# A change to a kernel

A Trainium2 kernel in raw Bass. Each change is traced through the code before it is run; then its result is given, and at the end why.

## The inputs

From the reference program:

~~~python
kernel_name = 'mk_recurrent_d1_jaxref_r4_ec16e7'
~~~

The reference program's inputs, by name, type and shape:

~~~text
L0_attn_x: float32 [8, 512, 512]
L0_attn_Wq: float32 [512, 512]
L0_attn_Wk: float32 [512, 128]
L0_attn_Wv: float32 [512, 128]
L0_attn_Wo: float32 [512, 512]
L0_attn_head_scales: float32 [8]
L0_ffn_gate_w: float32 [8, 512]
L0_ffn_W: float32 [512, 512]
L0_ffn_atoms: float32 [64, 4096]
L0_ffn_expert_atom_weights: float32 [8, 64]
L0_ffn_importance: float32 [8, 4096]
L0_ffn_mask_idx: int32 [4096]
~~~

## The kernel

This version passes the check below. Parts that the changes do not touch are left out, as marked.

~~~python
from contextlib import ExitStack
import concourse.bass as bass
from concourse import mybir
F32 = mybir.dt.float32
F32R = mybir.dt.float32r
BF16 = mybir.dt.bfloat16
I32 = mybir.dt.int32
U32 = mybir.dt.uint32
ALU = mybir.AluOpType
ACT = mybir.ActivationFunctionType
AX = mybir.AxisListType.X
P = 128
# ... lines 13 to 20 left out
E, A, NS = 8, 64, 4096
NSC = NS // P
TOPK = 2
NJ = TOPK * B * T // P + E
# ... lines 25 to 32 left out
NG = B * H
# ... lines 34 to 40 left out
def tile_at(g, r):
    for i in range(NI):
        n = batch_at(g, r + 2 * i)
        if n is not None:
# ... lines 45 to 48 left out
def _step_uses(g):
    uses = []
    for v, r in ((0, R_K0), (1, R_K1)):
        n = batch_at(g, r)
        if n is not None:
            uses += [("kh", n, v), ("kl", n, v)]
    n = batch_at(g, R_GEO)
    if n is not None:
        uses += [("tk", n), ("tq", n)]
    if route_at(g) is not None:
        uses += [("route", route_at(g))]
    t = tile_at(g, R_XT)
    if t is not None:
# ... lines 62 to 64 left out
    if t is not None:
        uses += [("pa", t)]
    t = tile_at(g, R_PB)
    if t is not None:
        uses += [("pb", t)]
    n = batch_at(g, R_MAX)
    if n is not None:
        uses += [("mm", n)]
    return uses
def route_at(g):
    return g // H if g >= 0 and g % H == 1 else None
# ... lines 76 to 83 left out
def build(nc, x, Wq, Wk, Wv, Wo, head_scales, gate_w, ffn_W, atoms, expert_atom_weights, importance,
# ... lines 85 to 89 left out
    upd_d = nc.dram_tensor("upd_d", (C * C + P, E), F32, kind="Internal").ap()
    x_f = x.rearrange("b t c -> (b t) c")
    out_f = out.rearrange("b t c -> (b t) c")
    with ExitStack() as ctx:
        def sem(name):
            return ctx.enter_context(nc.semaphore(name))
        def psum(name, shape, dt=F32):
            return ctx.enter_context(nc.psum_tensor(name, shape, dt))
        def keep(name, shape, dt=F32):
# ... lines 99 to 102 left out
        before = keep("before", [P, P], BF16)
# ... lines 104 to 121 left out
        UPD = keep("UPD", [P, NSC, E])
        DSTI = keep("DSTI", [P, NSC], I32)
        whole = ExitStack()
# ... lines 125 to 134 left out
        SIG = DP[:, 3 * NS:3 * NS + NSC * E]
# ... lines 136 to 159 left out
        idx_col = pb("idx_col", [P, NSC], I32)
        ibits = pb("ibits", [P, 2, NSC], I32)
        fcol = pb("fcol", [P, 4, NSC])
        idx_t = pb("idx_t", [NSC, 2, P], I32)
        UPR = pb("UPR", [P, NSC, 3, E], BF16)
# ... lines 165 to 190 left out
        TIX = rb("TIX", [P, 1], I32)
# ... lines 192 to 243 left out
        scv = [sb(f"scv{k}", [P, E]) for k in range(2)]
# ... lines 245 to 247 left out
        PL = cmpj[0:NJ].rearrange("j n e -> j (n e)")[:, 0:2 * P].rearrange("j (p e) -> j p e", e=2)
        TLI = keep("TLI", [P, NJ], I32)
        GL = keep("GL", [P, NJ])
        GI = [keep(f"GI{k}", [P, 1], I32) for k in range(4)]
        GG = [keep(f"GG{k}", [P, 1]) for k in range(2)]
        XG = [stage[k // 2][:].rearrange("p r e -> p (r e)")[:, k % 2 * C:(k % 2 + 1) * C] for k in range(4)]
        YG = [stage[2][:].rearrange("p r e -> p (r e)")[:, k * C:(k + 1) * C] for k in range(2)]
        XGTH = [keep(f"XGTH{k}", [P, NC, P], F32R) for k in range(2)]
        XGTL = [keep(f"XGTL{k}", [P, NC, P], F32R) for k in range(2)]
        experts = ExitStack()
        DPH = experts.enter_context(nc.sbuf_tensor("DPH", [P, NC * E * C], F32R))
        DPHv = DPH[:].rearrange("p (c e r) -> p c e r", c=NC, e=E)
        experts.close()
        WOR = AOL
        WOH = keep("WOH", [P, NC, C], F32R)
        WOL = keep("WOL", [P, NC, C], F32R)
        FI = [[keep(f"FI{k}{m}", [P, 1], I32) for m in range(TOPK)] for k in range(FS)]
        FY = [[keep(f"FY{k}{m}", [P, C]) for m in range(TOPK)] for k in range(FS)]
        FX = [keep(f"FX{k}", [P, C]) for k in range(FS)]
        FA = [keep(f"FA{k}", [P, C]) for k in range(FS)]
        FATH = [keep(f"FATH{k}", [P, NC, P], F32R) for k in range(2)]
        FATL = [keep(f"FATL{k}", [P, NC, P], F32R) for k in range(2)]
        FO = [keep(f"FO{k}", [P, C]) for k in range(FS)]
        early_in = sem("early_in")
        consts_in = sem("consts_in")
        late_in = sem("late_in")
        passed = sem("passed")
        weights_in = sem("weights_in")
        zero_made = sem("zero_made")
        zeroed = sem("zeroed")
        pre = {n: sem("pre_" + n) for n in ("pe", "act", "dve", "pool")}
        fills = sem("fills")
        x_in = [sem(f"x_in{k}") for k in range(2)]
        xn_out = [sem(f"xn_out{k}") for k in range(2)]
        ao_out = [sem(f"ao_out{k}") for k in range(2)]
        work_full = [sem(f"work_full{k}") for k in range(2)]
        work_free = [sem(f"work_free{k}") for k in range(2)]
        stats_made = sem("stats_made")
        bst_made = sem("bst_made")
        mv_made = sem("mv_made")
        rstd_made = sem("rstd_made")
        xn_made = sem("xn_made")
        xh_made = sem("xh_made")
        rope_parts = sem("rope_parts")
        top_made = sem("top_made")
        qk_made = sem("qk_made")
        khi_made = sem("khi_made")
        klo_made = sem("klo_made")
        qhi_made = sem("qhi_made")
        qlo_made = sem("qlo_made")
        geo_a = sem("geo_a")
        geo_cols = sem("geo_cols")
        kr_made = sem("kr_made")
        cum_made = sem("cum_made")
        qn_made = sem("qn_made")
        nmg_made = sem("nmg_made")
        kg_made = sem("kg_made")
        sc_full = sem("sc_full")
        gs_full = sem("gs_full")
        nm_made = sem("nm_made")
        l_made = sem("l_made")
        rl_made = sem("rl_made")
        rr_made = sem("rr_made")
        c_made = sem("c_made")
        ct_full = sem("ct_full")
        ct_made = sem("ct_made")
        o_full = sem("o_full")
        ao_made = sem("ao_made")
        sc_slot = sem("sc_slot")
        scattered = sem("scattered")
        routing = sem("routing")
        route_cs = sem("route_cs")
        oh_made = sem("oh_made")
        gate_in = sem("gate_in")
        gate_out = sem("gate_out")
        places = sem("places")
        prow_made = sem("prow_made")
        tix_made = sem("tix_made")
        posi_made = sem("posi_made")
        pl_rows = sem("pl_rows")
        pairs_out = sem("pairs_out")
        pairs_in = sem("pairs_in")
        lists_made = sem("lists_made")
        stage_in = [sem(f"stage_in{k}") for k in range(STAGES)]
        dp_made = sem("dp_made")
        gi_made = sem("gi_made")
        xg_in = [sem(f"xg_in{k}") for k in range(4)]
        xg_read = sem("xg_read")
        xgh_made = sem("xgh_made")
        xgt_made = sem("xgt_made")
        dph_made = sem("dph_made")
        dpl_made = sem("dpl_made")
        wo_in = sem("wo_in")
        wo_made = sem("wo_made")
        fah_made = sem("fah_made")
        gg_made = sem("gg_made")
        yg_made = sem("yg_made")
        y_full = sem("y_full")
        y_out = [sem(f"y_out{k}") for k in range(2)]
        fi_made = sem("fi_made")
        fy_in = [sem(f"fy_in{k}") for k in range(FS)]
        fx_in = [sem(f"fx_in{k}") for k in range(FS)]
        fa_in = [sem(f"fa_in{k}") for k in range(FS)]
        fa_read = sem("fa_read")
        fat_made = sem("fat_made")
        s_full = sem("s_full")
        z_made = sem("z_made")
        g_made = sem("g_made")
        sg_made = sem("sg_made")
        fo_made = sem("fo_made")
        out_out = [sem(f"out_out{k}") for k in range(FS)]
        block = ctx.enter_context(nc.Block())
        def work_wait(eng, sems, name):
            eng.wait_ge(sems[WHERE[name] % 2], WHERE[name] // 2 + 1)
        def work_emptied(eng, name):
            eng.wait_ge(work_free[WHERE[name] % 2], WHERE[name] // 2 + 2)
        def wsem(name, sems):
            return sems[WHERE[name] % 2]
        def wbank(name):
            return work[WHERE[name] % 2]
        EXPS = {"s3": 1, "s2": 2, "g3": 3, "s01": 5, "g2": 6, "g01": 8}
        DVE_SLOTS, DVE_SOFTMAX, DVE_WEIGHTS, DVE_VALUES, DVE_EARLIER, DVE_PLACES = 1, 5, 11, 23, 30, 37
        ACT_SUM, ACT_AWT, ACT_WEIGHTS, ACT_SIG = 1, 2, 4, 5
        PE_SLOTS, PE_AWT, PE_GATE, PE_IMP, PE_DELTA, PE_SUM, PE_COUNT = 1, 2, 3, 4, 5, 6, 7
        FILLS = 11
        DP_ORDER = [(c, r) for c in (3, 2, 0, 1) for r in range(NC)]
        LISTS = 3
        @block.sync
        def _(sp):
            for dst, src in ((ident[:], c_ident), (eaw[:], expert_atom_weights),
                             (idx_t[:, 0, :], mask_idx.rearrange("(n p) -> n p", p=P))):
                sp.dma_start(dst, src).then_inc(early_in, 16)
            sp.dma_start(X[0][:], x_f[0:P, :]).then_inc(x_in[0], 16)
            sp.dma_start(X[1][:], x_f[P:2 * P, :]).then_inc(x_in[1], 16)
            sp.dma_start(gw[:], gate_w).then_inc(weights_in, 16)
            for dst, src in ((WQ, Wq), (WKV[:, :, 0:KC], Wk), (WKV[:, :, KC:2 * KC], Wv)):
                sp.dma_start(dst, src.rearrange("(k p) n -> p k n", p=P)).then_inc(weights_in, 16)
            for dst, src in ((idx_row, mask_idx.rearrange("(a s) -> a s", a=1).broadcast_to((P, NS))),
                             (imp_sb, importance), (at_sb, atoms), (rope[:], c_rope.rearrange("p (a i d) -> p a i d", a=2, i=NI)),
                             (rows_f[:], c_rows), (hs[:, 1, :], head_scales.rearrange("(a h) -> a h", a=1).broadcast_to((P, H))),
                             (dirs[:], c_dirs.rearrange("p (a h d) -> p a h d", a=2, h=H)), (onehot[:], c_onehot)):
                sp.dma_start(dst, src).then_inc(consts_in, 16)
            sp.dma_start(WF[:], ffn_W.rearrange("(k p) c -> p k c", p=P)).then_inc(late_in, 16)
            def traffic(t):
                row = t * P
                sp.wait_ge(xn_made, t + 1)
                sp.dma_start(xn_d[row:row + P, :], XN[t % 2][:]).then_inc(xn_out[t % 2], 16)
                if t + 2 < NT:
                    sp.dma_start(X[t % 2][:], x_f[row + 2 * P:row + 3 * P, :]).then_inc(x_in[t % 2], 16)
            def heads_out(b, half):
                src = AOL[:] if b == B - 1 else AO
                cols = slice(half * (C // 2), (half + 1) * (C // 2))
                sp.wait_ge(ao_made, b * H + (half + 1) * REP)
                sp.dma_start(ao_d[b * T:b * T + T, cols].rearrange("(i p) c -> p i c", p=P), src[:, :, cols]) \
                    .then_inc(ao_out[half], 16)
            for i in range(NI):
                traffic(i)
                if i == 0:
                    sp.wait_ge(zero_made, 1)
                    sp.dma_start(pair_d.rearrange("(p n) e -> p (n e)", p=P), zsrc[:, 0:(E * CT + E) * 2]) \
                        .then_inc(zeroed, 16)
                for m in (2 * i, 2 * i + 1):
                    sp.dma_start(upd_d[m * 32768:(m + 1) * 32768, :].rearrange("(p n) e -> p (n e)", p=P),
                                 zsrc).then_inc(zeroed, 16)
            for g in range(FIRST, NG - H):
                if g > 0 and g % H == 0:
                    heads_out(g // H - 1, 1)
                t = tile_at(g, R_NORM)
                if t is not None:
                    traffic(t)
                if g % H == 4 and g > 0:
                    heads_out(g // H, 0)
            heads_out(B - 2, 1)
            for k in range(2):
                sp.wait_ge(xn_out[k], 16 * (NT // 2 + 1))
                sp.wait_ge(x_in[k], 16 * (NT // 2))
            sp.wait_ge(rstd_made, NT)
            sp.wait_ge(scattered, 16 * NSC)
            work_wait(sp, work_full, ("qt", (B - 1) * H + 2))
            for n, (c, r) in enumerate(DP_ORDER):
                if n >= STAGES:
                    sp.wait_ge(dp_made, n - STAGES + 1)
                sp.dma_start(stage[n % STAGES][:], upd_d[c * P * C:(c + 1) * P * C, :]
                             .rearrange("(p r) e -> p r e", p=P)[:, r * P:(r + 1) * P, :]) \
                    .then_inc(stage_in[n % STAGES], 16)
            for half in range(2):
                heads_out(B - 1, half)
            for half in range(2):
                sp.wait_ge(ao_out[half], 16 * B)
            sp.dma_start(WOR[:], Wo.rearrange("(k p) n -> p k n", p=P)).then_inc(wo_in, 16)
            with sp.Fori(0, NJ // 2) as q:
                made = [sp.snap(q * 2 + (k + 3)) for k in range(2)]
                row = [sp.snap(q * (2 * P) + k * P) for k in range(2)]
                for k in range(2):
                    sp.wait_ge(yg_made, made[k])
                    sp.dma_start(y_d[bass.ds(row[k], P), :], YG[k]).then_inc(y_out[k], 16)
            sp.wait_ge(yg_made, NJ + 2)
            for k in range(FS):
                sp.dma_start(FA[k][:], ao_d[k * P:(k + 1) * P, :]).then_inc(fa_in[k], 16)
                sp.dma_start(FX[k][:], x_f[k * P:(k + 1) * P, :]).then_inc(fx_in[k], 16)
            with sp.Fori(1, NT // FS) as q:
                made = [sp.snap(q * FS + (k - FS + 1)) for k in range(FS)]
                row = [sp.snap(q * (FS * P) + k * P) for k in range(FS)]
                done = [sp.snap(q * (FS * P) + (k - FS) * P) for k in range(FS)]
                for k in range(FS):
                    sp.wait_ge(fa_read, made[k])
                    sp.dma_start(FA[k][:], ao_d[bass.ds(row[k], P), :]).then_inc(fa_in[k], 16)
                    sp.wait_ge(fo_made, made[k])
                    sp.dma_start(out_f[bass.ds(done[k], P), :], FO[k][:]).then_inc(out_out[k], 16)
                    sp.dma_start(FX[k][:], x_f[bass.ds(row[k], P), :]).then_inc(fx_in[k], 16)
            for k in range(FS):
                n = NT - FS + k
                sp.wait_ge(fo_made, n + 1)
                sp.dma_start(out_f[n * P:(n + 1) * P, :], FO[k][:]).then_inc(out_out[k], 16)
            for k in range(FS):
                sp.wait_ge(out_out[k], 16 * (NT // FS + 1))
        @block.gpsimd
        def _(pool):
            def low(n, i):
                q = QHL[n % 2]
                pool.wait_ge(khi_made, n * NI + (i + 1))
                pool.tensor_tensor(KLD[:, i, :, :, :],
                                   QK[:, i, QC:].rearrange("p (v d) -> p v d", v=KVH).unsqueeze(2)
                                   .broadcast_to((P, KVH, 2, DH)),
                                   KHD[:, i, :, :, :], op=ALU.subtract).then_inc(klo_made, 1)
                pool.wait_ge(qhi_made, n * NI + (i + 1))
                pool.tensor_tensor(q[:, i, :, 1, :], QK[:, i, 0:QC].rearrange("p (h d) -> p h d", h=H),
                                   q[:, i, :, 0, :], op=ALU.subtract).then_inc(qlo_made, 1)
            def inverse_deviation(t):
                pool.wait_ge(stats_made, t + 1)
# ... lines 478 to 483 stand in the diff
                pool.sem_inc(passed, 1)
# ... lines 485 to 491 stand in the diff
                    work_emptied(pool, ("tk", n))
                if g >= 2:
                    pool.wait_ge(gs_full, (g - 1) * 3)
                pool.tensor_scalar(KG[g % 2][0:24, :], KRX[n % 2][0:24, :], onehot[0:24, h:h + 1], None, ALU.mult) \
                    .then_inc(kg_made, 1)
            pool.memset(CTS[:], 0.0).then_inc(zero_made, 1)
            pool.memset(maskN[:], 0.0).then_inc(pre["pool"], 1)
            pool.memset(before[:], 1.0).then_inc(pre["pool"], 1)
            pool.wait_ge(pre["pool"], 2)
            pool.affine_select(out=maskN[:], in_=maskN[:], compare_op=ALU.is_ge, fill=NEG, base=0,
                               pattern=[[-1, P]], channel_multiplier=1).then_inc(fills, 1)
            pool.affine_select(out=before[:], in_=before[:], compare_op=ALU.is_gt, fill=0.0, base=0,
                               pattern=[[1, P]], channel_multiplier=-1).then_inc(fills, 1)
            for dst, value in ((ones_row[:], 1.0), (mhalf[:], -0.5), (TQ[:], 0.0), (TK[:], 0.0),
                               (QG[0][:].bitcast(F32), 0.0), (QG[1][:].bitcast(F32), 0.0),
                               (KG[0][:].bitcast(F32), 0.0), (KG[1][:].bitcast(F32), 0.0),
                               (CMX[:], 0.0)):
                pool.memset(dst, value).then_inc(fills, 1)
            pool.wait_ge(fills, FILLS)
            pool.sem_inc(z_made, FS)
            pool.sem_inc(xg_read, 4)
            for t in range(NI):
                inverse_deviation(t)
            for i in range(NI):
                low(0, i)
            one_head_rows(0)
            one_head_rows(1)
            inverse_deviation(NI)
            pool.wait_ge(zeroed, 16 * 9)
            pool.wait_ge(pre["dve"], DVE_PLACES)
            for c in range(NI):
                scatter(c)
            def scatter_pairs(b):
                pool.wait_ge(prow_made, b + 1)
                pool.sem_inc(passed, 1)
                for i in range(NI):
                    for m in range(TOPK):
                        pool.indirect_dma_start(
                            out=pair_d, out_offset=bass.IndirectOffsetOnAxis(ap=posb[:, b % 2, i, m:m + 1], axis=0),
                            in_=prow[:, b % 2, i, m, :], in_offset=None).then_inc(pairs_out, 16)
            for g in range(FIRST, NG):
                t = tile_at(g - 1, R_LEAD)
                if t is not None:
                    low(t // NI, t % NI)
                if 0 <= g < NG - 2:
                    one_head_rows(g + 2)
                t = tile_at(g, R_NORM)
                if t is not None and t + 1 < NT:
                    inverse_deviation(t + 1)
                if 0 <= g < NG - H and g % 2 == 0:
                    scatter(NI + g // 2)
                if g >= 0 and g % H == 3:
                    scatter_pairs(g // H)
            pool.wait_ge(tix_made, 1)
            pool.wait_ge(lists_made, 1)
            pool.wait_ge(pairs_out, 16 * TOPK * NT)
            pool.indirect_dma_start(
                out=PL.rearrange("j p e -> j (p e)"), out_offset=None, in_=pair_d.rearrange("(j p) e -> j (p e)", p=P),
                in_offset=bass.IndirectOffsetOnAxis(ap=TIX[0:NJ, 0:1], axis=0)).then_inc(pairs_in, 16)
            pool.wait_ge(dp_made, NC * NC)
            pool.wait_ge(l_made, NG * 8)
            pool.wait_ge(ao_made, B * H)
            pool.wait_ge(lists_made, LISTS)
            with pool.Fori(0, NJ // 4) as q:
                for k in range(4):
# ... lines 557 to 560 left out
                    pool.indirect_dma_start(
                        out=XG[k], out_offset=None, in_=xn_d,
                        in_offset=bass.IndirectOffsetOnAxis(ap=GI[k][:, 0:1], axis=0)).then_inc(xg_in[k], 16)
# ... lines 564 to 566 left out
            with pool.Fori(0, NT // FS) as q:
                for k in range(FS):
# ... lines 569 to 573 left out
                    for m in range(TOPK):
                        pool.indirect_dma_start(
                            out=FY[k][m][:], out_offset=None, in_=y_d,
                            in_offset=bass.IndirectOffsetOnAxis(ap=FI[k][m][:, 0:1], axis=0)).then_inc(fy_in[k], 16)
        @block.tensor
        def _(pe):
# ... lines 580 to 702 left out
            def step(g):
                ahead, now, behind = 0 <= g < NG - 1, g >= 0, g > 0
                if ahead:
                    scores(g + 1, "s3")
                if behind:
                    values(g - 1, 3)
                if ahead:
                    scores(g + 1, "s2")
                    rank_one(g + 1, "g3")
                if behind:
                    values(g - 1, 2)
                if ahead:
                    scores(g + 1, "s01")
                if now:
                    weight_rows(g, 0)
                if behind:
                    values(g - 1, 1)
                    values(g - 1, 0)
                if ahead:
                    rank_one(g + 1, "g2")
                if now:
                    weight_rows(g, 1)
                for v, r in ((0, R_K0), (1, R_K1)):
                    n = batch_at(g, r)
                    if n is not None:
                        k_rows(n, v)
                n = batch_at(g, R_GEO)
                if n is not None:
                    geo_rows(n)
                if route_at(g) is not None:
                    route_counts(route_at(g))
                t = tile_at(g, R_XT)
                if t is not None:
                    transpose_x(t)
                if ahead:
# ... lines 738 to 740 left out
                if now:
                    weight_rows(g, 2)
                if t is not None:
                    project_q(t)
                t = tile_at(g, R_PB)
                if t is not None:
                    project_rest(t)
                n = batch_at(g, R_MAX)
                if n is not None:
# ... lines 750 to 752 left out
            tr(SG[2][:, 0:NSC], idx_t[:, 1, :].bitcast(F32), NSC).then_inc(pre["pe"], 1)
# ... lines 754 to 767 left out
            for n in range(NSC):
                last = pe.transpose(SG[0][:, n * E:(n + 1) * E], imp_sb[:, n * P:(n + 1) * P], ident[A:A + E, A:A + E])
            last.then_inc(pre["pe"], 1)
            for n in range(NSC):
# ... lines 772 to 778 left out
            for n in range(NSC):
                m, o = n // (NSC // 2), n % (NSC // 2) * 3 * E
# ... lines 781 to 788 left out
            for n in range(NSC):
# ... lines 790 to 876 left out
            for k in range(FS):
                if k + 1 < FS:
                    out_rows(NT // FS - 1, k + 1)
                out_project(NT // FS - 1, k)
        @block.scalar
        def _(act):
            act.sem_inc(xgt_made, 2)
            def x_columns(t):
                name = ("xt", t)
                work_wait(act, work_full, name)
                act.activation(XTH[t % 2][:].rearrange("p c t -> p (c t)"), wbank(name)[:], ACT.Copy) \
                    .then_inc(xh_made, 1)
            def take_q(t):
                name = ("pa", t)
                if t >= 2:
                    act.wait_ge(qk_made, t - 1)
                work_wait(act, work_full, name)
                act.activation(QR[t % 2][:, 0:QC], wbank(name)[:, 0:QC], ACT.Copy).then_inc(wsem(name, work_free), 1)
            def take_rest(t):
                name, n, i = ("pb", t), t // NI, t % NI
                work_wait(act, work_full, name)
                src = wbank(name)
                act.activation(QR[t % 2][:, QC:QC + KC], src[:, 0:KC], ACT.Copy)
                act.activation(V[:, n % 3, i, :, :], src[:, KC:2 * KC].rearrange("p (v d) -> p v d", v=KVH), ACT.Copy)
                act.activation(LG[:, n % 2, i, :], src[:, 2 * KC:2 * KC + E], ACT.Copy) \
                    .then_inc(wsem(name, work_free), 1)
            def gate_exponential(n):
                act.wait_ge(gate_in, n + 1)
                act.activation(gd[:, 1, :], gd[:, 0, :], ACT.Exp).then_inc(gate_out, 1)
            def leading(n, i):
                act.wait_ge(qk_made, n * NI + (i + 1))
                act.activation(KHD[:, i, :, :, :].bitcast(F32R),
                               QK[:, i, QC:].rearrange("p (v d) -> p v d", v=KVH).unsqueeze(2)
                               .broadcast_to((P, KVH, 2, DH)), ACT.Copy).then_inc(khi_made, 1)
                act.activation(QHL[n % 2][:, i, :, 0, :].bitcast(F32R),
                               QK[:, i, 0:QC].rearrange("p (h d) -> p h d", h=H), ACT.Copy).then_inc(qhi_made, 1)
            def rows(name, dst, n):
                work_wait(act, work_full, name)
                return act.activation(dst, wbank(name)[0:n, :], ACT.Copy) \
                    .then_inc(wsem(name, work_free), 1)
            def geo_copies(n):
                rows(("tk", n), KRX[n % 2][:], 80)
                rows(("tq", n), QG[n % 2][0:24, :], 24)
            def k_copies(n, v):
                rows(("kh", n, v), K1[:, v, :], P)
                rows(("kl", n, v), K2[:, v, :], P)
            def exp_scores(g, i):
                act.wait_ge(nm_made, g * NI + {3: 1, 2: 2, 1: 4, 0: 4}[i])
                bank, at_ = {3: (0, 0), 2: (1, 0), 1: (0, 0), 0: (0, 2 * P)}[i]
                w = P * (i + 1)
                act.activation(PT[g % 2][:, OFF[i]:OFF[i] + w], SG[bank][:, at_:at_ + w], ACT.Exp,
                               bias=NM[:, g % 2, i:i + 1], accum_out=LS[:, g % 2, 0, i:i + 1]).then_inc(l_made, 1)
            def exp_rank_one(g, i):
                n, h = g // H, g % H
                if i == NI - 1 and h == 0:
                    act.wait_ge(nmg_made, n + 1)
                act.wait_ge(gs_full, g * 3 + {3: 1, 2: 2, 1: 3, 0: 3}[i])
                bank, at_ = {3: (2, 0), 2: (1, 0), 1: (2, 0), 0: (2, 2 * P)}[i]
                w = P * (i + 1)
                act.activation(GT[:, g % 2, OFF[i]:OFF[i] + w], SG[bank][:, at_:at_ + w], ACT.Exp,
                               bias=NMG[:, n % 2, i, h:h + 1], accum_out=LS[:, g % 2, 1, i:i + 1]).then_inc(l_made, 1)
            def take_weights(g, k):
                u = g * 3 + k
                at_, w = ((OFF[3], 512), (OFF[2], 384), (OFF[1], 384))[k]
                act.wait_ge(ct_full, u + 1)
# ... lines 942 to 959 stand in the diff
                    exp_rank_one(g + 1, 2)
                if now:
                    take_weights(g, 1)
                for v, r in ((0, R_K0), (1, R_K1)):
                    n = batch_at(g, r)
                    if n is not None:
                        k_copies(n, v)
                n = batch_at(g, R_GEO)
                if n is not None:
                    geo_copies(n)
                t = tile_at(g, R_XT)
                if t is not None:
                    x_columns(t)
                if ahead:
                    exp_rank_one(g + 1, 1)
                    exp_rank_one(g + 1, 0)
                if 0 <= g < NG - 2:
                    rows(("qt", g + 2), QT[g % 2][:], P)
                if now:
                    take_weights(g, 2)
                t = tile_at(g, R_LEAD)
                if t is not None:
                    leading(t // NI, t % NI)
                n = batch_at(g, R_CHOICES)
                if n is not None:
                    gate_exponential(n)
            act.wait_ge(pre["dve"], DVE_SOFTMAX - 2)
            act.activation(eaw[:], eaw[:], ACT.Exp, bias=est[:, 1:2], accum_out=est[:, 2:3]).then_inc(pre["act"], 1)
            act.wait_ge(pre["pe"], PE_AWT)
            act.activation(awT[:], SG[0][0:A, 0:E], ACT.Copy).then_inc(pre["act"], 1)
            act.wait_ge(weights_in, 16 * 4)
            act.activation(WXH[:, :, 0:QC], WQ, ACT.Copy, scale=DH ** -0.5).then_inc(pre["act"], 1)
            act.activation(WXH[:, :, QC:QC + 2 * KC], WKV, ACT.Copy).then_inc(pre["act"], 1)
            x_columns(0)
            x_columns(1)
            take_q(0)
            take_rest(0)
            act.wait_ge(pre["pe"], PE_IMP)
            act.activation(SIG, SG[0][:, 0:NSC * E], ACT.Exp, scale=-1.0).then_inc(pre["act"], 1)
            x_columns(2)
            take_q(1)
            take_rest(1)
            x_columns(3)
            take_q(2)
            take_rest(2)
            act.wait_ge(pre["pe"], PE_DELTA)
            leading(0, 0)
            take_q(3)
            take_rest(3)
            leading(0, 1)
            for k in range(NC):
                work_wait(act, work_full, ("w", k))
                act.activation(WT[:, k, :], wbank(("w", k))[:], ACT.Copy) \
                    .then_inc(wsem(("w", k), work_free), 1)
            leading(0, 2)
            leading(0, 3)
            act.wait_ge(fills, FILLS)
            geo_copies(0)
            k_copies(0, 0)
            k_copies(0, 1)
            for g in range(2):
                rows(("qt", g), QT[g][:], P)
            gate_exponential(0)
            exp_scores(0, 3)
            exp_scores(0, 2)
            exp_rank_one(0, 3)
            exp_scores(0, 1)
            exp_scores(0, 0)
            exp_rank_one(0, 2)
            exp_rank_one(0, 1)
            exp_rank_one(0, 0)
# ... lines 1031 to 1051 left out
        def _(dve):
# ... lines 1053 to 1061 left out
            def stats(t):
# ... lines 1063 to 1069 left out
                dve.tensor_scalar(veps[slot][:], mv[slot][:, 1:2], EPS, None, ALU.add).then_inc(stats_made, 1)
# ... lines 1071 to 1085 left out
            def rotate(t):
# ... lines 1087 to 1103 left out
                dve.tensor_tensor(QK[:, i, :].rearrange("p (h d) -> p h d", d=DH), rt1[:], rt2[:],
                                  op=ALU.add).then_inc(qk_made, 1)
# ... lines 1106 to 1158 left out
            def combine(g, i):
                cols = slice(OFF[i], OFF[i] + P * (i + 1))
                dve.scalar_tensor_tensor(PT[g % 2][:, cols], GT[:, g % 2, cols], RR[:, g % 2, i:i + 1], PT[g % 2][:, cols],
                                         ALU.mult, ALU.add).then_inc(c_made, 1)
            def take_values(g):
                b, h = g // H, g % H
                if h % REP == 0 and 0 < b < B - 1:
                    dve.wait_ge(ao_out[h // REP], b * 16)
                dve.wait_ge(o_full, g + 1)
                dst = AOL if b == B - 1 else AO
                dve.scalar_tensor_tensor(dst[:, :, h * DH:(h + 1) * DH], O[:], hs[:, 0, h:h + 1],
                                         RL[:, g % 3, 0, :].unsqueeze(2).broadcast_to((P, NI, DH)),
                                         ALU.mult, ALU.mult).then_inc(ao_made, 1)
# ... lines 1172 to 1193 left out
            def choices(n):
# ... lines 1195 to 1203 left out
                dve.tensor_tensor(CSB[:], OHB[:, :, 0, :], OHB[:, :, 1, :], op=ALU.add).then_inc(route_cs, 1)
            def take_counts(b):
                name = ("route", b)
                work_wait(dve, work_full, name)
                dve.tensor_copy(CNT[:].rearrange("p i e -> p (i e)"), wbank(name)[:, 0:(NI + 1) * E]) \
                    .then_inc(wsem(name, work_free), 1)
            def pair_rows(b):
# ... lines 1211 to 1213 left out
                dve.tensor_tensor(PB[:], CNT[:, 0:NI, :], RB[:].unsqueeze(1).broadcast_to((P, NI, E)),
                                  op=ALU.add).then_inc(places, 1)
                dve.tensor_scalar(gd[:, 2, :], gd[:, 1, :], 1.0, None, ALU.add).then_inc(places, 1)
# ... lines 1217 to 1219 left out
                dve.tensor_tensor(RB[:], RB[:], CNT[:, NI, :], op=ALU.add).then_inc(places, 1)
# ... lines 1221 to 1228 left out
            def expert_starts():
# ... lines 1230 to 1235 left out
                route(dve.memset(ones_f[:], 1.0))
                route(dve.tensor_tensor(padc[:, 0, :], RB[:], caps, op=ALU.subtract))
                route(dve.tensor_scalar(cnti[:, 0, :], padc[:, 0, :], float(P - 1), None, ALU.add))
                route(dve.tensor_scalar(cnti[:, 1, :], cnti[:, 0, :], -P, None, ALU.bitwise_and))
                route(dve.tensor_copy(padc[:, 1, :], cnti[:, 1, :]))
                route(dve.tensor_tensor_scan(padc[:, 2, :], ones_f[:], padc[:, 1, :], 0.0, ALU.mult, ALU.add))
                route(dve.tensor_tensor(padc[:, 3, :], padc[:, 2, :], padc[:, 1, :], op=ALU.subtract))
                route(dve.tensor_tensor(padc[:, 4, :], padc[:, 3, :], caps, op=ALU.subtract))
            def tile_rows():
                p128 = rows_f[:, NJ + 2 * E + 2:NJ + 2 * E + 3]
                route(dve.tensor_scalar(ecol[:, 0, :], padc[:, 2, :], p128, None, ALU.is_le))
                route(dve.reduce_sum(ec1[:, 0:1], ecol[:, 0, :], AX))
                route(dve.tensor_scalar(ec1[:, 1:2], ec1[:, 0:1], float(E - 1), None, ALU.min))
                route(dve.tensor_scalar(ecol[:, 1, :], enum, ec1[:, 1:2], None, ALU.is_equal))
                route(dve.tensor_tensor(ecol[:, 2, :], ecol[:, 1, :], padc[:, 4, :], op=ALU.mult))
                route(dve.reduce_sum(ec1[:, 2:3], ecol[:, 2, :], AX))
                route(dve.tensor_tensor(ec1[:, 3:4], p128, ec1[:, 2:3], op=ALU.subtract))
                dve.tensor_scalar(TIX[:], ec1[:, 3:4], 1.0 / P, None, ALU.mult).then_inc(tix_made, 1)
            def tile_experts():
                route(dve.tensor_tensor(cmpj[:], rows_f[:, 0:NJ].unsqueeze(2).broadcast_to((P, NJ, E)),
                                        padc[:, 2, :].unsqueeze(1).broadcast_to((P, NJ, E)), op=ALU.is_ge))
                route(dve.reduce_sum(ejf[:], cmpj[:], AX))
                dve.tensor_scalar(eji[:], ejf[:], float(E - 1), None, ALU.min).then_inc(lists_made, 1)
            def row_choices():
                route(dve.tensor_tensor(OH[:], IX[:, :, 0:TOPK].unsqueeze(3).broadcast_to((P, NT, TOPK, E)),
                                        enum.unsqueeze(1).unsqueeze(1).broadcast_to((P, NT, TOPK, E)),
                                        op=ALU.is_equal))
            def row_offsets():
                route(dve.tensor_tensor(OH[:], OH[:], padc[:, 4, :].unsqueeze(1).unsqueeze(1)
                                        .broadcast_to((P, NT, TOPK, E)), op=ALU.mult))
                route(dve.reduce_sum(posf[:], OH[:], AX))
            def row_places():
                route(dve.tensor_tensor(posf[:], posf[:], LPOS[:], op=ALU.add))
                dve.tensor_copy(posi[:], posf[:]).then_inc(posi_made, 1)
            def piece(n):
                c, r = DP_ORDER[n]
                if n == NC:
                    for half in range(2):
                        dve.wait_ge(ao_out[half], 16 * (B - 1))
                if n == 3 * NC:
                    work_wait(dve, work_full, ("qt", NG - 1))
                dve.wait_ge(stage_in[n % STAGES], 16 * (n // STAGES + 1))
                cols = slice(r * P, (r + 1) * P)
                dve.tensor_tensor(DPv[:, c, :, cols], stage[n % STAGES][:].rearrange("p r e -> p e r"),
                                  WT[:, c, cols].unsqueeze(1).broadcast_to((P, E, P)), op=ALU.add).then_inc(dp_made, 1)
            LATE_PIECES = {1: 2, 2: 1, 3: 1, 4: 3, 5: 3, 6: 3, 7: 2}
            def heads_step(g):
                b, h = g // H, g % H
                ahead, now, behind = 0 <= g < NG - 1, g >= 0, g > 0
                if now:
                    inverse_sums(g)
                if ahead:
                    row_max(g + 1, 3)
                if now:
                    ratios(g)
                    combine(g, 3)
                if ahead:
                    row_max(g + 1, 2)
                n = batch_at(g, R_GEO)
                if n is not None:
                    geo_columns(n)
                if now:
                    combine(g, 2)
                if ahead:
                    row_max(g + 1, 1)
                    row_max(g + 1, 0)
# ... lines 1302 to 1320 stand in the diff
                if n is not None:
                    geo_extremes(n)
                n = batch_at(g, R_MAX)
                if n is not None:
                    choose(n)
                    geo_maxima(n)
                n = batch_at(g, R_CHOICES)
                if n is not None:
                    choices(n)
                if b == B - 1:
                    if h == 3:
                        expert_starts()
                        tile_rows()
                        tile_experts()
                    done = sum(LATE_PIECES.get(m, 0) for m in range(h))
                    for m in range(LATE_PIECES.get(h, 0)):
                        piece(done + m)
            dve.wait_ge(early_in, 16 * 3)
            step(dve.tensor_copy(idx_t[:, 1, :].bitcast(F32), idx_t[:, 0, :]))
            step(dve.reduce_max(est[:, 0:1], eaw[:], AX))
            step(dve.tensor_scalar(est[:, 1:2], est[:, 0:1], -1.0, None, ALU.mult))
            dve.wait_ge(pre["act"], ACT_SUM)
            step(dve.reciprocal(est[:, 3:4], est[:, 2:3]))
            step(dve.tensor_scalar(eaw[:], eaw[:], est[:, 3:4], None, ALU.mult))
            assert count[0] == DVE_SOFTMAX
            dve.wait_ge(pre["pe"], PE_SLOTS)
            step(dve.tensor_copy(idx_col[:], SG[2][:, 0:NSC]))
            stats(0)
            normalise(0)
            dve.wait_ge(pre["act"], ACT_WEIGHTS)
            step(dve.scalar_tensor_tensor(WXL[:, :, 0:QC], WQ, DH ** -0.5, WXH[:, :, 0:QC].bitcast(F32),
                                          ALU.mult, ALU.subtract))
            step(dve.tensor_tensor(WXL[:, :, QC:QC + 2 * KC], WKV, WXH[:, :, QC:QC + 2 * KC].bitcast(F32),
                                   op=ALU.subtract))
            dve.wait_ge(pre["pe"], PE_GATE)
            gate_t = SG[2][:, 64:64 + NC * E].rearrange("p (k e) -> p k e", k=NC)
            step(dve.tensor_copy(WXH[:, :, WCOLS - E:WCOLS], gate_t))
            step(dve.tensor_tensor(WXL[:, :, WCOLS - E:WCOLS], gate_t, WXH[:, :, WCOLS - E:WCOLS].bitcast(F32),
                                   op=ALU.subtract))
            step(dve.tensor_copy(identb[:], ident[:]))
            assert count[0] == DVE_WEIGHTS
            low_x(0)
            normalise(1)
            low_x(1)
            dve.wait_ge(consts_in, 16 * 8)
            step(dve.tensor_scalar(hs[:, 0, :], hs[:, 1, :], -1.0, 1.0, ALU.mult, ALU.add))
            step(dve.tensor_scalar(hs[:, 0, :], hs[:, 0, :], 1e-30, None, ALU.add))
            step(dve.reciprocal(hs[:, 2, :], hs[:, 0, :]))
            step(dve.tensor_tensor(hs[:, 2, :], hs[:, 2, :], hs[:, 1, :], op=ALU.mult))
            step(dve.tensor_tensor(EQ.rearrange("p (n s) -> p n s", n=NSC),
                                   idx_row.rearrange("p (n s) -> p n s", n=NSC),
                                   idx_col[:].unsqueeze(2).broadcast_to((P, NSC, P)), op=ALU.is_equal))
            normalise(2)
            dve.wait_ge(pre["act"], ACT_SIG)
            step(dve.tensor_scalar(SIG, SIG, 1.0, None, ALU.add))
            step(dve.reciprocal(SIG, SIG))
            dve.wait_ge(pre["pe"], PE_DELTA)
            step(dve.tensor_tensor(UPD[:].rearrange("p n e -> p (n e)"), SG[1][:, 0:NSC * E], SIG, op=ALU.mult))
            rest = SIG.rearrange("p (n e) -> p n e", e=E)
            step(dve.tensor_copy(UPR[:, :, 0, :], UPD[:]))
            step(dve.tensor_tensor(rest, UPD[:], UPR[:, :, 0, :], op=ALU.subtract))
            step(dve.tensor_copy(UPR[:, :, 1, :], rest))
            step(dve.tensor_tensor(UPR[:, :, 2, :], rest, UPR[:, :, 1, :], op=ALU.subtract))
            assert count[0] == DVE_VALUES
            low_x(2)
# ... lines 1386 to 1389 left out
            for m in range(2):
                sums = SG[m][:, 0:NSC // 2 * 3 * E].rearrange("p (n a e) -> p n a e", a=3, e=E)
                half = UPD[:, m * (NSC // 2):(m + 1) * (NSC // 2), :]
                step(dve.tensor_copy(half, sums[:, :, 0, :]))
                step(dve.tensor_tensor(half, half, sums[:, :, 1, :], op=ALU.add))
                step(dve.tensor_tensor(half, half, sums[:, :, 2, :], op=ALU.add))
            step(dve.tensor_tensor(EQB.rearrange("p (n s) -> p n s", n=NSC), EQ.rearrange("p (n s) -> p n s", n=NSC),
                                   before[:].unsqueeze(1).broadcast_to((P, NSC, P)), op=ALU.mult))
# ... lines 1398 to 1403 left out
            step(dve.tensor_tensor(fcol[:, 0, :], ibits[:, 0, :], ibits[:, 1, :], op=ALU.add))
            step(dve.tensor_scalar(fcol[:, 2, :], fcol[:, 0, :], -1.0, rows_f[:, NJ + E + 1:NJ + E + 2],
                                   ALU.mult, ALU.add))
            dve.wait_ge(pre["pe"], PE_COUNT)
            step(dve.scalar_tensor_tensor(fcol[:, 3, :], SG[1][:, 0:NSC], 1.0, fcol[:, 2, :], ALU.min, ALU.mult))
            step(dve.tensor_tensor(fcol[:, 0, :], fcol[:, 0, :], fcol[:, 3, :], op=ALU.add))
            step(dve.tensor_copy(DSTI[:], fcol[:, 0, :]))
            assert count[0] == DVE_PLACES
            step(dve.tensor_scalar(tokn[:], rows_f[:, 0:NT], rows_f[:, NJ + E:NJ + E + 1], None, ALU.add))
# ... lines 1413 to 1424 left out
            take_values(NG - 1)
# ... lines 1426 to 1468 left out
            def mixed(q, k):
# ... lines 1470 to 1477 left out
                dve.tensor_tensor(FO[k][:], FY[k][0][:], FY[k][1][:], op=ALU.add).then_inc(z_made, 1)
            def finished(q, k):
# ... lines 1480 to 1484 left out
                dve.tensor_tensor(FO[k][:], FO[k][:], FX[k][:], op=ALU.add).then_inc(fo_made, 1)
# ... lines 1486 to 1535 left out
~~~

## The check

Each version is built for the chip and then run in the instruction-level simulator with its race detector on. The run must end, and the outputs must be finite and agree with the reference within bounds. A version can fail by a data race, a semaphore race, a deadlock, NaN or inf, wrong values, a read of memory that it has not written, or a refusal by the build. The simulator fills memory that was never written with NaN and refuses most reads of bytes that still belong to an earlier tile.

## Change 1, to the kernel above

~~~diff
--- before.py
+++ after.py
@@ -478,6 +478,8 @@
                 pool.tensor_tensor(rstd[t % 2][:], veps[t % 2][:], mhalf[:], op=ALU.pow).then_inc(rstd_made, 1)
             def scatter(c):
                 idx, val = DSTI[:, c:c + 1], UPD[:, c, :]
+                if c >= 1:
+                    pool.wait_ge(scattered, 16 * c)
                 pool.tensor_copy(sci[c % 2][:], idx).then_inc(sc_slot, 1)
                 pool.tensor_copy(scv[c % 2][:], val).then_inc(sc_slot, 1)
                 pool.wait_ge(sc_slot, 2 * (c + 1))
@@ -485,7 +487,6 @@
                 pool.indirect_dma_start(
                     out=upd_d, out_offset=bass.IndirectOffsetOnAxis(ap=sci[c % 2][:, 0:1], axis=0),
                     in_=scv[c % 2][:], in_offset=None, compute_op=ALU.add).then_inc(scattered, 16)
-                pool.wait_ge(scattered, 16 * (c + 1))
             def one_head_rows(g):
                 n, h = g // H, g % H
                 if h == 0:
@@ -942,18 +943,18 @@
                 act.activation(CTS[:, g % 2, at_:at_ + w], CB[u % 2][:, 0:w], ACT.Copy).then_inc(ct_made, 1)
             def step(g):
                 ahead, now = 0 <= g < NG - 1, g >= 0
+                if ahead:
+                    exp_scores(g + 1, 3)
+                    exp_scores(g + 1, 2)
+                    exp_rank_one(g + 1, 3)
+                if now:
+                    take_weights(g, 0)
                 t = tile_at(g - 1, R_XT)
                 if t is not None:
                     take_q(t)
                 t = tile_at(g - 1, R_PB)
                 if t is not None:
                     take_rest(t)
-                if ahead:
-                    exp_scores(g + 1, 3)
-                    exp_scores(g + 1, 2)
-                    exp_rank_one(g + 1, 3)
-                if now:
-                    take_weights(g, 0)
                 if ahead:
                     exp_scores(g + 1, 1)
                     exp_scores(g + 1, 0)
@@ -1302,19 +1303,19 @@
                 if now:
                     combine(g, 1)
                     combine(g, 0)
-                if behind:
-                    take_values(g - 1)
+                if route_at(g) is not None:
+                    take_counts(b)
                 t = tile_at(g, R_XT)
                 if t is not None:
                     low_x(t)
+                if behind:
+                    take_values(g - 1)
                 t = tile_at(g, R_ROPE)
                 if t is not None:
                     rotate(t)
                 t = tile_at(g, R_NORM)
                 if t is not None:
                     normalise(t)
-                if route_at(g) is not None:
-                    take_counts(b)
                 if g >= 0 and h == R_PAIRS - H:
                     pair_rows(b)
                 n = batch_at(g, R_GEO)
~~~

### Trace

1. Hunks in order.
- Pool `scatter(c)`: the wait `scattered >= 16*(c+1)` after the DMA becomes `scattered >= 16*c` before the copies. Touches sci, scv, upd_d, sc_slot.
- ACT `step`: `take_q` and `take_rest` (QR, V, LG, work banks, work_free) move behind `exp_scores(g+1,3)`, `exp_scores(g+1,2)`, `exp_rank_one(g+1,3)` and `take_weights(g,0)`.
- DVE `heads_step`: `take_counts(b)` moves ahead of `low_x`, and `take_values(g-1)` moves behind it. Touches CNT, O, AO, work banks.

2. Scatter, first trips. c=0: no wait, copies raise sc_slot to 2, DMA raises scattered to 16. c=1: waits for 16, then copies into slot 1 and issues. c=2: waits for 32, so the DMA that read sci[0] and scv[0] is complete before they are rewritten. c=31: waits for 496. Two accumulates into upd_d never overlap. The Trainium skill's DMA page requires waiting for the earlier accumulate's semaphore, and `pool.wait_ge(scattered, 16 * c)` does that with the full count. Only one scatter is ever in flight, so no other increment can meet the wait.

3. Who covers the last scatter? The pool no longer waits for 512. SP has `sp.wait_ge(scattered, 16 * NSC)` before it loads stage from upd_d. `piece` waits for stage_in, and the pool waits for dp_made before its expert loop. Later overlays reached through those waits follow scatter 31. The pair gather before that uses PL, pair_d and TIX, not scv or upd_d.

4. Does other pool work now overlap a scatter harmfully? `one_head_rows` writes KG, `inverse_deviation` writes rstd, and `scatter_pairs` writes pair_d under pairs_out. None names sci, scv or upd_d.

5. ACT move, data side. `exp_scores(g+1,3)` writes PT[(g+1)%2], last read by PE for head g-1. `take_weights(g-1,2)` waited for ct_full in the preceding ACT step, so those reads are complete. GT and LS of the same parity were read by DVE for g-1, before `row_max(g+1,..)` raised nm_made. Neither relied on waits inside `take_q`.

6. Does moving `take_q` close a cycle through the two work banks? In step g-1 PE may fill xt, qt, pa or pb. ACT empties pa and pb in step g, now after needing s3, s2, g3 and weight_rows(g,0). In PE's step g those four come before its first work-bank use (`k_rows` or later). DVE supplies row_max(g+1,3), row_max(g+1,2) and combine(g,3) before any work-bank read of its step. So across the step boundary there is no cycle.

7. Inside step g-1: could `mm` need the bank of `pa`? With pa, pb and mm all in one step, mm takes pa's bank, PE stops before step g, and ACT would wait for s3 first: a deadlock. That needs R_XT and R_PB tiles in one step. `tile_at` spaces tiles by two steps, so offsets of different parity never coincide. With pa alone, mm takes the preceding different bank, emptied in the same ACT step. The R_ constants are left out, so this cannot be fully settled; no printed line shows the coincidence.

8. Likewise, DVE `rotate` in step g needs `take_rest`. If R_ROPE were the same step as pb, DVE would wait on ACT's next step, which wants row_max not yet issued. ACT's `tile_at(g - 1, R_PB)` suggests rotation one step later; the constant is left out. With one step later, ACT reaches `take_rest` using only DVE work earlier in that step.

9. Values moved past: `take_q(t)` still waits for qk_made t-1, from an earlier rotate. V and LG are written slightly later. Work_free increments on ACT keep their order, since exponentials and `take_weights` do not touch it.

10. DVE move. `take_counts` needs route, filled by PE after kh, kl, tk and tq. ACT empties those after take_weights(g,1), needing combine(g,2), already issued. PE fills route before xt, so the new order matches PE's. `low_x` needs xt and the ACT copy, neither needing take_values(g-1).

11. Does delayed `take_values(g-1)` block PE? O is next written by values(g,..) in PE step g+1. PE in step g needs only take_values(g-2). RL is indexed g%3, so its slot is not overwritten in this step. CNT is written earlier but `pair_rows` of the prior batch ran steps before, and its own waits on `places` cover its reads of CNT. Heads_out only waits longer on ao_made.

12. Weighing. The riskiest new access is the rewrite of sci and scv with a DMA possibly outstanding, closed by `pool.wait_ge(scattered, 16 * c)`. The remaining risk is deadlock through the hidden step offsets in steps 7 and 8. No printed line yields a fault, so a pass is forecast.

Verdict before the run: it passes the check (chance of passing: 77 in 100).

### Result

The version passed the check. It also gave the right result on a Trainium2 chip.

## Why change 1 passed

A near version failed with a data race:

~~~text
RaceCondition: Single-core race (core 0)
READ(upd_d) without proper synchronization with prior op WRITE(upd_d) that updates scattered0 to 144, but this READ only waited on scattered0 >= 128. Both are SDMA packets (numbered per (queue, engine) ring, over the whole run, in the order their producers registered them): prior is packet #40 on SWDGE queue 0 (qPoolDynamic) engine 14; current is packet #41 on SWDGE queue 0 (qPoolDynamic) engine 0: different SDMA engines of one queue, and nothing but a waited semaphore orders packets across engines. Remedy: wait the earlier DMA's semaphore before issuing the later one, or keep every packet of  [cut]
[cut]
~~~

From that version to this one:

~~~diff
--- before.py
+++ after.py
@@ -315,5 +315,5 @@
         ao_made = sem("ao_made")
         sc_slot = sem("sc_slot")
-        scattered = [sem(f"scattered{k}") for k in range(2)]
+        scattered = sem("scattered")
         routing = sem("routing")
         route_cs = sem("route_cs")
@@ -423,6 +423,5 @@
                 sp.wait_ge(x_in[k], 16 * (NT // 2))
             sp.wait_ge(rstd_made, NT)
-            for k in range(2):
-                sp.wait_ge(scattered[k], 16 * (NSC // 2))
+            sp.wait_ge(scattered, 16 * NSC)
             work_wait(sp, work_full, ("qt", (B - 1) * H + 2))
             for n, (c, r) in enumerate(DP_ORDER):
@@ -480,6 +479,6 @@
             def scatter(c):
                 idx, val = DSTI[:, c:c + 1], UPD[:, c, :]
-                if c >= 2:
-                    pool.wait_ge(scattered[c % 2], 16 * (c // 2))
+                if c >= 1:
+                    pool.wait_ge(scattered, 16 * c)
                 pool.tensor_copy(sci[c % 2][:], idx).then_inc(sc_slot, 1)
                 pool.tensor_copy(scv[c % 2][:], val).then_inc(sc_slot, 1)
@@ -488,5 +487,5 @@
                 pool.indirect_dma_start(
                     out=upd_d, out_offset=bass.IndirectOffsetOnAxis(ap=sci[c % 2][:, 0:1], axis=0),
-                    in_=scv[c % 2][:], in_offset=None, compute_op=ALU.add).then_inc(scattered[c % 2], 16)
+                    in_=scv[c % 2][:], in_offset=None, compute_op=ALU.add).then_inc(scattered, 16)
             def one_head_rows(g):
                 n, h = g // H, g % H
~~~

The easiest place to break was the scatter chain. Each DMA uses `compute_op=ALU.add`, so it reads rows of `upd_d` and writes them later. The change removes the trailing `pool.wait_ge(scattered, 16 * (c + 1))`, and `if c >= 1: pool.wait_ge(scattered, 16 * c)` takes over: scatter c is issued only after all c earlier ones have delivered their full count. SP's `sp.wait_ge(scattered, 16 * NSC)` covers the last one before `upd_d` is loaded.

The near version kept one semaphore per slot and waited on `scattered[c % 2]` for `16 * (c // 2)`. That protects `sci` and `scv`, but not `upd_d` between neighbours. In its message, `scattered0` reaches 144 = 16*9 with the ninth even scatter, c=16. The reader had waited only for 128, the wait c=16 itself made. The reader is likely c=17, which waits on `scattered1` instead.

The rule comes from both sources. The message says that only a waited semaphore orders packets across engines; the DMA page of the Trainium skill says an accumulate beside another access of the same bytes can lose a write, so the earlier semaphore must be waited on.

The ACT and DVE moves only reorder work. The passing run shows no deadlock from them.

The trace in hindsight. Step 2 decided it: c=1 waits for 16, c=2 for 32 and c=31 for 496, so no two accumulates into `upd_d` overlap. Step 3 closed the last one with 16*32 = 512 on SP. The near version's message confirms that this was the real hazard, though step 12 ranked the rewrite of `sci` and `scv` as riskiest, which the near version also guarded.

Steps 7 and 8 rested on the left-out R_ constants, and step 7 also on left-out lines of `_step_uses`. The result settles both doubts for this build: neither cycle was met. It does not print the constants.

To carry over. When a wait behind an accumulating DMA is moved or split by buffer slot, check that each DMA still waits for the full count of the immediately preceding one into the same destination, beyond the one that last used its source slot.
